# A change to a kernel

A Trainium2 kernel in raw Bass. Each change is traced through the code before it is run; then its result is given, and at the end why.

## The inputs

From the reference program:

~~~python
kernel_name = 'mk_gnn_preln_d4_gnn_r32_32d014'
~~~

The reference program's inputs, by name, type and shape:

~~~text
x: float32 [3125, 128]
src: int32 [50000]
dst: int32 [50000]
edge_type_474: int32 [50000]
edge_weight1: float32 [50000, 1]
L0_gnn_q_w0: float32 [128, 128]
L0_gnn_q_b0: float32 [128]
L0_gnn_k_w0: float32 [128, 128]
L0_gnn_k_b0: float32 [128]
L0_gnn_v_w0: float32 [128, 128]
L0_gnn_v_b0: float32 [128]
L0_gnn_s_w0: float32 [128, 128]
L0_gnn_s_b0: float32 [128]
L0_gnn_q_w1: float32 [128, 128]
L0_gnn_q_b1: float32 [128]
L0_gnn_k_w1: float32 [128, 128]
L0_gnn_k_b1: float32 [128]
L0_gnn_v_w1: float32 [128, 128]
L0_gnn_v_b1: float32 [128]
L0_gnn_s_w1: float32 [128, 128]
L0_gnn_s_b1: float32 [128]
L1_gnn_W1: float32 [128, 128]
L1_gnn_att_src1: float32 [1, 128]
L1_gnn_att_dst1: float32 [1, 128]
L1_gnn_b1: float32 [128]
L1_gnn_W2: float32 [128, 128]
L1_gnn_att_src2: float32 [1, 128]
L1_gnn_att_dst2: float32 [1, 128]
L1_gnn_b2: float32 [128]
L2_gnn_W_qkv: float32 [384, 128]
L2_gnn_W_out: float32 [128, 128]
L3_gnn_rel_emb: float32 [475, 128]
L3_gnn_w_edge: float32 [128, 128]
L3_gnn_w_node: float32 [128, 128]
L3_gnn_w_comp: float32 [128, 128]
~~~

## The kernel

This version passes the check below. Parts that the changes do not touch are left out, as marked.

~~~python
import concourse.bass as bass
from concourse import mybir
from contextlib import ExitStack
N, D, E = 3125, 128, 50000
P = 128
NTL = -(-N // P)
# ... lines 7 to 21 stand in the diff
    ("gat", 1, 128, 132, True, "dst"),
    ("gat", 1, 128, 132, True, "dst"),
# ... lines 24 to 26 left out
def done(count):
    return count + 1 + CR
def build(nc, a, out):
    f32, bf16, i32 = mybir.dt.float32, mybir.dt.bfloat16, mybir.dt.int32
    ALU = mybir.AluOpType
    ACT = mybir.ActivationFunctionType
    X = mybir.AxisListType.X
    rec_dram = {k: nc.dram_tensor(f"rec_{k}", (P * TILES, 4), i32).ap() for k in ("dst", "src")}
    table = [nc.dram_tensor(f"table_{n}", (NPAD, l[3]), f32).ap() for n, l in enumerate(LAYERS)]
    with ExitStack() as ctx:
        def sb(name, shape, dt=f32, c=ctx):
            return c.enter_context(nc.sbuf_tensor(name, shape, dt))
        def sem(name):
            return ctx.enter_context(nc.semaphore(name))
        ident = sb("ident", [P, P])
        ident_bf = sb("ident_bf", [P, P], bf16)
        big_ident = sb("big_ident", [P, P], bf16)
        iota_row = sb("iota_row", [P, P])
# ... lines 45 to 51 stand in the diff
        s_chain = sem("s_chain")
        s_npb = sem("s_npb")
# ... lines 54 to 59 left out
        with ExitStack() as part:
            def sp_(name, shape, dt=f32):
                return sb(name, shape, dt, part)
# ... lines 63 to 73 stand in the diff
            offs = sp_("offs", [EP, NTL])
            tc_i = sp_("tc_i", [P, NTL], i32)
            tc_f = sp_("tc_f", [P, NTL])
            te_f = sp_("te_f", [P, NTL])
            pos_f = sp_("pos_f", [EP, EC])
            pos_i = sp_("pos_i", [EP, EC], i32)
            lo_i = sp_("lo_i", [EP, EC], i32)
# ... lines 81 to 87 stand in the diff
            st_rec = sp_("st_rec", [EP, 2, SB, 4], i32)
            ps_before = part.enter_context(nc.psum_tensor("ps_before", [P, NTL], f32))
            ps_total = part.enter_context(nc.psum_tensor("ps_total", [P, NTL], f32))
# ... lines 91 to 93 left out
            def _(sp):
# ... lines 95 to 101 left out
                sp.wait_ge(s_scat[1], 2 * (EC // (2 * SB)) * SB * 16)
# ... lines 103 to 106 left out
            def _(pool):
                nc.gpsimd.iota(iota_row[:], [[1, P]], base=0, channel_multiplier=0,
# ... lines 109 to 115 stand in the diff
                pool.wait_ge(s_const, 5)
                nc.gpsimd.memset(fill[:, :, 1:2], 2 * P).then_inc(s_const, 1)
                nc.gpsimd.affine_select(out=ident[:], in_=ones_row[:], compare_op=ALU.is_equal, fill=0.0, base=0,
                                        pattern=[[-1, P]], channel_multiplier=1).then_inc(s_const, 1)
                nc.gpsimd.affine_select(out=before[:], in_=ones_row[:], compare_op=ALU.is_gt, fill=0.0, base=0,
                                        pattern=[[1, P]], channel_multiplier=-1).then_inc(s_const, 1)
                pool.wait_ge(s_fill, 32)
                for q, k in enumerate(("dst", "src")):
                    pool.wait_ge(s_pos, q + 1)
                    half = EC // (2 * SB)
                    def scatter(m, h, reused):
                        if reused:
                            pool.wait_ge(s_scat[h], m * (SB * 16) + q * half * SB * 16)
                        cols = bass.ds(m * (2 * SB) + h * SB, SB)
# ... lines 130 to 133 left out
                        for c in range(SB):
                            nc.gpsimd.indirect_dma_start(
                                out=rec_dram[k][:, :],
                                out_offset=bass.IndirectOffsetOnAxis(ap=st_idx[:, h, c:c + 1], axis=0),
# ... lines 138 to 144 left out
            def _(pe):
# ... lines 146 to 150 left out
            def _(dve):
                count = [0]
                def link(ins):
                    count[0] += 1
                    ins.then_inc(s_chain, 1)
                    dve.wait_ge(s_chain, count[0])
# ... lines 157 to 162 left out
                for q, k in enumerate(("dst", "src")):
                    key, other = keys[:, col[k], :], keys[:, 1 - col[k], :]
# ... lines 165 to 175 left out
                                                      0.0, ALU.add, ALU.max))
                    link(nc.vector.tensor_copy(last[:, 1:NTL + 1], cum[:, :, EC - 1]))
# ... lines 178 to 190 stand in the diff
                    link(nc.vector.tensor_tensor(cum[:], cum[:], offs[:].unsqueeze(2).broadcast_to([EP, NTL, EC]),
                                                 ALU.add))
# ... lines 193 to 195 left out
                    link(nc.vector.tensor_scalar(lo_i[:], pos_i[:], P - 1, None, ALU.bitwise_and))
                    link(nc.vector.tensor_scalar(hi_i[:], pos_i[:], 7, None, ALU.logical_shift_right))
# ... lines 198 to 205 stand in the diff
                dve.wait_ge(s_rec, 32)
                for k in ("dst", "src"):
                    link(nc.vector.tensor_copy(local[k][:], rec[k][:, :, 1]))
        HEAD = {n: l[1] for n, l in enumerate(LAYERS)}
        WMAX = 3 * (P + 1)
        XN = sb("XN", [P, NTL, D])
        HN = sb("HN", [P, NTL, D])
        QN = sb("QN", [P, NTL, D])
        SK = sb("SK", [P, NTL, D + 4])
        ARENA = sb("ARENA", [P, NTL * 136 + NTL * 256])
        MX = sb("MX", [P, NTL, 8])
# ... lines 217 to 226 left out
        HS = sb("HS", [P, 2, 3, P])
        HT = sb("HT", [P, 2, 3, P])
        idx = sb("idx", [P, UN, BT], i32)
# ... lines 230 to 238 stand in the diff
        ST = sb("ST", [96, 2, P], bf16)
# ... lines 240 to 251 stand in the diff
        ps_oht = psum[2]
        ps_me = psum[3]
        ps_st = psum[3]
        ps_sb = psum[4:6]
        ps_ct = psum[6:8]
        ps_ht = psum[0:2]
        ps_pj = psum[4:6]
# ... lines 259 to 261 left out
        S = {n: sem(n) for n in names}
        gathered = [sem(f"gathered{k}") for k in range(UN)]
# ... lines 264 to 277 left out
        s_end = sem("s_end")
# ... lines 279 to 284 stand in the diff
        KV = ARENA[:, NTL * 136:NTL * 136 + NTL * 256].rearrange("p (t c) -> p t c", t=NTL)
        def gb(l):
# ... lines 287 to 313 stand in the diff
            n_in = 0
# ... lines 315 to 328 left out
            for l, (kind, _, _, width, _, _) in enumerate(LAYERS):
                sp.wait_ge(s_tw, l + 1)
                src = {"conv": KV, "qkv": KV, "gat": SK[:], "kg": HN[:]}[kind]
# ... lines 332 to 339 left out
        def _(pool):
# ... lines 341 to 353 left out
            def h_tile(t):
                return HN[:, bass.ds(t, 1), :]
# ... lines 356 to 382 stand in the diff
        def _(act):
# ... lines 384 to 386 left out
            def evacuate_ht(j, par, parts=1):
                act.wait_ge(s_htps, j + 3)
                act.wait_ge(s_pj, j + 1)
                nc.scalar.activation(HT[:, par, 0:parts, :],
                                     ps_ht[par][:, 0:parts * P].rearrange("p (a b) -> p a b", a=parts),
                                     ACT.Copy).then_inc(s_ht, 1)
            def node_tiles(base, parts=1):
# ... lines 394 to 396 left out
                evacuate_ht(base + NTL - 1, 0, parts)
# ... lines 398 to 435 stand in the diff
            node_tiles(NTL)
# ... lines 437 to 462 left out
            nc.scalar.activation(PR[:, 0, 0:3, :], ps_pj[0][:, 0:3 * P].rearrange("p (a b) -> p a b", a=3),
# ... lines 464 to 470 stand in the diff
                for i in range(parts):
                    last = nc.tensor.transpose(ps_ht[par][:, i * P:(i + 1) * P], HS[:, par, i, :], ident[:])
                last.then_inc(s_htps, 1)
                pe.wait_ge(s_ht, j + 3)
                pe.wait_ge(s_pjr, j + 1)
                for i in range(parts):
                    last = nc.tensor.matmul(ps_pj[par][:, i * P:i * P + width], HT[:, par, i, :], w(i),
                                            start=True, stop=True)
                last.then_inc(s_pj, 1)
            def node_tiles(base, w, parts, width):
# ... lines 481 to 483 left out
                node_tile(base + NTL - 1, 0, w, parts, width)
# ... lines 485 to 496 stand in the diff
                    for t in range(BT):
                        last = nc.tensor.transpose(ps_oht[:, t * P:(t + 1) * P], OH[:, k, t, :], ident[:])
# ... lines 499 to 569 stand in the diff
                softmax_layer(q)
            node_tiles(5 * NTL, lambda i: WOUT[:], 1, D)
            softmax_layer(5)
# ... lines 573 to 579 stand in the diff
                ins.then_inc(s_node, 1)
                dve.wait_ge(s_node, count[0])
# ... lines 582 to 607 left out
            def normalised_heads(l, guard_add):
# ... lines 609 to 625 left out
                else:
                    for i in range(h):
                        link(nc.vector.tensor_tensor(s[:, :, i, 0:c], s[:, :, i, 0:c], over(NW[:, :, i]), ALU.mult))
# ... lines 629 to 649 stand in the diff
                        nc.vector.tensor_tensor(PR[:, 0], qe, g[:, :, 0:D], ALU.mult).then_inc(S["prod_ready"], 1)
                        dve.wait_ge(S["prod_ready"], done(gb(l) + n))
                        nc.vector.tensor_reduce(SC[:, par, :, :].rearrange("p t h -> p (t h)"),
                                                PR[:, 0].rearrange("p t (h c) -> p (t h) c", h=h),
                                                X, ALU.add).then_inc(S["s_ready"], 1)
                    elif kind == "gat":
                        nc.vector.tensor_tensor(PR[:, 0, :, 0:1], qe[:, :, 0:1], g[:, :, D:D + 1],
                                                ALU.add).then_inc(S["prod_ready"], 1)
                        dve.wait_ge(S["prod_ready"], done(gb(l) + n))
                        nc.vector.scalar_tensor_tensor(s, PR[:, 0, :, 0:1], 0.2, PR[:, 0, :, 0:1],
                                                       ALU.mult, ALU.max).then_inc(S["s_ready"], 1)
                    else:
                        nc.vector.tensor_tensor(PR[:, 0], qe, g[:, :, D:2 * D], ALU.mult)
                        nc.vector.tensor_tensor(PR[:, 1], qe, g[:, :, 0:D], ALU.mult).then_inc(S["prod_ready"], 1)
                        dve.wait_ge(S["prod_ready"], done(gb(l) + n))
                        nc.vector.tensor_reduce(SC[:, par, :, 0], PR[:, 0], X, ALU.add)
                        nc.vector.tensor_reduce(SC[:, par, :, 1], PR[:, 1], X, ALU.add).then_inc(S["pair_ready"], 1)
# ... lines 667 to 672 stand in the diff
                        r = SR[:, par, 0:BT * h].rearrange("p (t h) -> p t h", h=h)
                        nc.vector.tensor_copy(s3[:, :, 0:h], s).then_inc(S["hi_ready"], 1)
                        dve.wait_ge(S["hi_ready"], done(mb(l) + n))
                        nc.vector.tensor_tensor(r, s, s3[:, :, 0:h], ALU.subtract).then_inc(S["rem_ready"], 1)
                        dve.wait_ge(S["rem_ready"], done(2 * (mb(l) + n)))
                        nc.vector.tensor_copy(s3[:, :, h:2 * h], r).then_inc(S["rem_ready"], 1)
                        dve.wait_ge(S["rem_ready"], done(2 * (mb(l) + n) + 1))
                        nc.vector.tensor_tensor(s3[:, :, 2 * h:3 * h], r, s3[:, :, h:2 * h],
                                                ALU.subtract).then_inc(S["s3_ready"], 1)
# ... lines 682 to 722 stand in the diff
                                wv[:, t, :, c:c + 1].broadcast_to([P, h, c]), ALU.mult)
                    elif h == 1:
# ... lines 725 to 779 stand in the diff
                link(nc.vector.memset(MX[:], -BIG))
            for s in S.values():
                dve.sem_inc(s, CR)
            dve.sem_inc(s_ht, 2)
            dve.sem_inc(s_htps, 2)
            dve.sem_inc(s_pj, 2)
# ... lines 786 to 884 left out
        for kind in ("W4", "B4"):
# ... lines 886 to 900 left out
~~~

## The check

Each version is built for the chip and then run in the instruction-level simulator with its race detector on. The run must end, and the outputs must be finite and agree with the reference within bounds. A version can fail by a data race, a semaphore race, a deadlock, NaN or inf, wrong values, a read of memory that it has not written, or a refusal by the build. The simulator fills memory that was never written with NaN and refuses most reads of bytes that still belong to an earlier tile. The race detector takes semaphore waits and drains, with what follows from them, as order. Queue order serves between TensorE's matmuls and transposes, except in the row-tile case below; on another engine it does not order a compute instruction's write after an earlier compute instruction's read, whatever the distance. It also counts as data races, when nothing orders them, two engines on one PSUM bank and 32-partition quadrant, reads included; two matmuls from different row tiles of one tiling mode into one bank and quadrant; and two Pool instructions in which different Q7 cores both read or both write the same 16 partitions, the cores being counted from each operand's start partition. A wait on an engine's compute instruction covers its earlier compute instructions. Most reads of SBUF or PSUM bytes last written under another tensor's name are refused, padding included.

## Change 1, to the kernel above

~~~diff
--- before.py
+++ after.py
@@ -7,15 +7,18 @@
 TAIL = N - (NTL - 1) * P
 NPAD = NTL * P
 EP, EC = 125, 400
-TILES = 416
 BT = 4
-NB = TILES // BT
+SLOTS = BT * P
+NB = (E + NTL * (SLOTS - 1)) // SLOTS
+TILES = NB * BT
 UN = 4
+LOOPS = (NB - 3) // UN
 BIG = float(2.0 ** 100)
 TINY = 1e-30
 CR = 8
 NREL = 475
-assert EP * EC == E and TILES % (BT * UN) == 0 and TILES >= (E + NTL * (P - 1)) // P
+SHIFT = SLOTS.bit_length() - 1
+assert EP * EC == E and SLOTS == 1 << SHIFT and NB - 1 - LOOPS * UN >= 2
 LAYERS = [
     ("conv", 8, 16, 256, True, "dst"),
     ("conv", 8, 16, 256, True, "dst"),
@@ -45,7 +48,7 @@
         ones_row = sb("ones_row", [P, P])
         rec = {k: sb(f"rec_sb_{k}", [P, TILES, 4], i32) for k in ("dst", "src")}
         local = {k: sb(f"local_{k}", [P, TILES]) for k in ("dst", "src")}
-        gid = {k: sb(f"gid_{k}", [P, TILES], i32) for k in ("dst", "src")}
+        gid = {k: sb(f"gid_{k}", [P, NB], i32) for k in ("dst", "src")}
         s_const = sem("s_const")
         s_load = sem("s_load")
         s_fill = sem("s_fill")
@@ -63,11 +66,11 @@
             keys = sp_("keys", [EP, 3, EC], i32)
             cum = sp_("cum", [EP, NTL, EC])
             hot = sp_("hot", [EP, NTL, EC])
-            cmp = sp_("cmp", [P, TILES, NTL])
+            cmp = sp_("cmp", [P, NB, NTL])
             bin_i = sp_("bin_i", [EP, EC], i32)
             bin_f = sp_("bin_f", [EP, EC])
             iota_bin = sp_("iota_bin", [P, NTL])
-            iota_tile = sp_("iota_tile", [P, TILES])
+            iota_batch = sp_("iota_batch", [P, NB])
             before = sp_("before", [P, P])
             last = sp_("last", [EP, NTL + 1])
             n_bin = sp_("n_bin", [EP, NTL])
@@ -81,7 +84,7 @@
             hi_i = sp_("hi_i", [EP, EC], i32)
             addr = {k: sp_(f"addr_{k}", [EP, EC], i32) for k in ("dst", "src")}
             recs = {k: sp_(f"recs_{k}", [EP, EC, 4], i32) for k in ("dst", "src")}
-            gid_f = sp_("gid_f", [P, TILES])
+            gid_f = sp_("gid_f", [P, NB])
             fill = sp_("fill", [P, TILES, 4], i32)
             SB = 8
             st_idx = sp_("st_idx", [EP, 2, SB], i32)
@@ -109,7 +112,7 @@
                                allow_small_or_imprecise_dtypes=True).then_inc(s_const, 1)
                 nc.gpsimd.iota(iota_bin[:], [[1, NTL]], base=0, channel_multiplier=0,
                                allow_small_or_imprecise_dtypes=True).then_inc(s_const, 1)
-                nc.gpsimd.iota(iota_tile[:], [[1, TILES]], base=0, channel_multiplier=0,
+                nc.gpsimd.iota(iota_batch[:], [[1, NB]], base=0, channel_multiplier=0,
                                allow_small_or_imprecise_dtypes=True).then_inc(s_const, 1)
                 nc.gpsimd.memset(ones_row[:], 1.0).then_inc(s_const, 1)
                 nc.gpsimd.memset(fill[:], 0).then_inc(s_const, 1)
@@ -178,13 +181,13 @@
                     nc.vector.tensor_tensor(n_bin[:], last[:, 1:NTL + 1], last[:, 0:NTL],
                                             ALU.subtract).then_inc(s_npb, 1)
                     dve.wait_ge(s_cnt, q + 1)
-                    link(nc.vector.tensor_scalar(tc_f[:], ps_total[:], float(P - 1), None, ALU.add))
+                    link(nc.vector.tensor_scalar(tc_f[:], ps_total[:], float(SLOTS - 1), None, ALU.add))
                     link(nc.vector.tensor_copy(tc_i[:], tc_f[:]))
-                    link(nc.vector.tensor_scalar(tc_i[:], tc_i[:], 7, None, ALU.logical_shift_right))
+                    link(nc.vector.tensor_scalar(tc_i[:], tc_i[:], SHIFT, None, ALU.logical_shift_right))
                     link(nc.vector.tensor_copy(tc_f[:], tc_i[:]))
                     link(nc.vector.tensor_tensor_scan(te_f[:], tc_f[:], tc_f[:], 0.0, ALU.add, ALU.max))
                     link(nc.vector.tensor_tensor(tc_f[:], te_f[:], tc_f[:], ALU.subtract))
-                    link(nc.vector.scalar_tensor_tensor(offs[:], tc_f[0:EP], float(P), ps_before[0:EP, :],
+                    link(nc.vector.scalar_tensor_tensor(offs[:], tc_f[0:EP], float(SLOTS), ps_before[0:EP, :],
                                                         ALU.mult, ALU.add))
                     link(nc.vector.tensor_tensor(offs[:], offs[:], last[:, 0:NTL], ALU.subtract))
                     link(nc.vector.tensor_scalar(offs[:], offs[:], -1.0, None, ALU.add))
@@ -198,8 +201,8 @@
                     nc.vector.scalar_tensor_tensor(addr[k][:], lo_i[:], float(TILES), hi_i[:],
                                                    ALU.mult, ALU.add).then_inc(s_pos, 1)
                     link(nc.vector.tensor_tensor(
-                        cmp[:], iota_tile[:].unsqueeze(2).broadcast_to([P, TILES, NTL]),
-                        te_f[:].unsqueeze(1).broadcast_to([P, TILES, NTL]), ALU.is_ge))
+                        cmp[:], iota_batch[:].unsqueeze(2).broadcast_to([P, NB, NTL]),
+                        te_f[:].unsqueeze(1).broadcast_to([P, NB, NTL]), ALU.is_ge))
                     link(nc.vector.tensor_reduce(gid_f[:], cmp[:], X, ALU.add))
                     link(nc.vector.tensor_scalar(gid_f[:], gid_f[:], float(NTL - 1), None, ALU.min))
                     link(nc.vector.tensor_copy(gid[k][:], gid_f[:]))
@@ -230,9 +233,10 @@
         idx_rel = sb("idx_rel", [P, UN, BT], i32)
         gat_buf = sb("gat_buf", [P, UN, BT, 256])
         OH = sb("OH", [P, UN, BT, P])
-        OHT = sb("OHT", [P, 2, BT, P])
-        NM = sb("NM", [P, 2, BT, P], bf16)
+        OHT = sb("OHT", [P, UN, BT, P])
+        NM = sb("NM", [P, UN, BT, P], bf16)
         PR = sb("PR", [P, 2, BT, D])
+        UR = sb("UR", [P, BT, D])
         SC = sb("SC", [P, 2, BT, 8])
         SR = sb("SR", [P, 2, BT * 8])
         S3 = sb("S3", [P, 2, BT * 24], bf16)
@@ -240,12 +244,12 @@
         SEL = {h: sb(f"SEL{h}", [BT * 3 * h, BT, h, P], bf16) for h in (8, 3, 1)}
         RT = {h: sb(f"RT{h}", [BT * 3 * h, BT, h]) for h in (8, 3, 1)}
         RE = {h: sb(f"RE{h}", [BT * 3 * h, 3, BT, h]) for h in (8, 3, 1)}
-        MS = sb("MS", [P, BT, 8])
-        MT = sb("MT", [P, 2, BT, 8])
-        CA = sb("CA", [P, 2, BT, 8])
-        CO = sb("CO", [P, 2, BT, 8])
+        MS = sb("MS", [P, 2, 8])
+        MT = sb("MT", [P, 2, 8])
+        CA = sb("CA", [P, 2, 8])
+        CO = sb("CO", [P, 2, 8])
         SU = sb("SU", [P, 2, BT, 8])
-        WV = sb("WV", [P, 2, BT, WMAX])
+        WV = sb("WV", [P, 2, BT * WMAX])
         SUMR = sb("SUMR", [P, 2, D])
         psum = [ctx.enter_context(nc.psum_tensor(f"bank{n}", [P, 512], f32)) for n in range(8)]
         ps_qe = psum[0:2]
@@ -279,6 +283,9 @@
         s_th = sem("s_th")
         s_out = sem("s_out")
         block = ctx.enter_context(nc.Block())
+        def weights_of(l, par):
+            h, c = LAYERS[l][1], LAYERS[l][2]
+            return WV[:, par, 0:BT * h * (c + 1)].rearrange("p (t h c) -> p t h c", t=BT, h=h)
         def acc(l):
             h, c = LAYERS[l][1], LAYERS[l][2]
             return ARENA[:, 0:NTL * h * (c + 1)].rearrange("p (t h c) -> p t h c", t=NTL, h=h)
@@ -287,27 +294,28 @@
             return l * NB
         def mb(l):
             return sum(NB for x in LAYERS[:l] if x[4])
-        def halves(l):
-            return 2 if LAYERS[l][1] == 8 else 1
         def sbb(l):
-            return sum(TILES * halves(i) for i in range(l) if LAYERS[i][4])
+            return sum(NB * x[1] for x in LAYERS[:l] if x[4])
         def gathers(l):
             return 2 if LAYERS[l][0] == "kg" else 1
-        def gbase(l):
-            return sum(gathers(i) for i in range(l)) * (NB // UN) * BT * 16
-        def arrived(l, q):
-            return gbase(l) + (q + 1) * (gathers(l) * BT * 16)
+        def arrived(l, q, k):
+            before = sum(gathers(i) for i in range(l)) * len(range(k, NB, UN)) * BT * 16
+            return before + (q + 1) * (gathers(l) * BT * 16)
+        def following(n, q, k, by):
+            return n + by, (q + (k + by) // UN if q is not None else None), (k + by) % UN
         def steps(eng, body):
-            with eng.Fori(0, (NB - UN) // UN) as m:
+            with eng.Fori(0, LOOPS) as m:
                 for j in range(UN):
-                    n = m * UN + (j + 1)
-                    body(n, m + (j + 1) // UN, (j + 1) % UN)
-            for n in range(NB - UN + 1, NB):
+                    body(m * UN + (j + 1), m + (j + 1) // UN, (j + 1) % UN)
+            for n in range(LOOPS * UN + 1, NB):
                 body(n, n // UN, n % UN)
+        def exists(n, by):
+            return by <= NB - 1 - LOOPS * UN if not isinstance(n, int) else 0 <= n + by < NB
         def cols(n):
             return bass.ds(n * BT, BT)
         def groups(eng, regs, l, n):
-            eng.load(regs, gid[LAYERS[l][5]][0:1, cols(n)])
+            at_ = bass.ds(n, len(regs))
+            eng.load(regs, gid[LAYERS[l][5]][0:1, at_])
             return [eng.snap(r, min_val=0, max_val=NTL - 1) for r in regs]
         @block.sync
         def _(sp):
@@ -356,27 +364,30 @@
             for l, (kind, _, _, width, _, key) in enumerate(LAYERS):
                 node_tiles(l, h_tile, 1)
                 pool.wait_ge(s_td, 16 * (l + 1))
+                def gather(n, k):
+                    pool.wait_ge(S["wv_ready"], done(gb(l) + n - UN))
+                    nc.gpsimd.tensor_copy(idx[:, k, :], rec[key][:, cols(n), 0]).then_inc(S["idx_ready"], 1)
+                    if kind == "kg":
+                        nc.gpsimd.tensor_copy(idx_rel[:, k, :], rec[key][:, cols(n), 2]).then_inc(S["rel_ready"], 1)
+                        pool.wait_ge(S["rel_ready"], done(n))
+                        pool.sem_inc(S["gather_issued"], 1)
+                    pool.wait_ge(S["idx_ready"], done(gb(l) + n))
+                    pool.sem_inc(S["gather_issued"], 1)
+                    for t in range(BT):
+                        nc.gpsimd.indirect_dma_start(
+                            out=gat_buf[:, k, t, 0:width], out_offset=None, in_=table[l][:, :],
+                            in_offset=bass.IndirectOffsetOnAxis(ap=idx[:, k, t:t + 1], axis=0),
+                        ).then_inc(gathered[k], 16)
+                        if kind == "kg":
+                            nc.gpsimd.indirect_dma_start(
+                                out=gat_buf[:, k, t, D:2 * D], out_offset=None, in_=a["L3_gnn_rel_emb"][:, :],
+                                in_offset=bass.IndirectOffsetOnAxis(ap=idx_rel[:, k, t:t + 1], axis=0),
+                            ).then_inc(gathered[k], 16)
                 with pool.Fori(0, NB // UN) as m:
                     for k in range(UN):
-                        n = m * UN + k
-                        pool.wait_ge(S["wv_ready"], done(gb(l) + n - UN))
-                        nc.gpsimd.tensor_copy(idx[:, k, :], rec[key][:, cols(n), 0]).then_inc(S["idx_ready"], 1)
-                        if kind == "kg":
-                            nc.gpsimd.tensor_copy(idx_rel[:, k, :], rec[key][:, cols(n), 2]).then_inc(S["rel_ready"], 1)
-                            pool.wait_ge(S["rel_ready"], done(n))
-                            pool.sem_inc(S["gather_issued"], 1)
-                        pool.wait_ge(S["idx_ready"], done(gb(l) + n))
-                        pool.sem_inc(S["gather_issued"], 1)
-                        for t in range(BT):
-                            nc.gpsimd.indirect_dma_start(
-                                out=gat_buf[:, k, t, 0:width], out_offset=None, in_=table[l][:, :],
-                                in_offset=bass.IndirectOffsetOnAxis(ap=idx[:, k, t:t + 1], axis=0),
-                            ).then_inc(gathered[k], 16)
-                            if kind == "kg":
-                                nc.gpsimd.indirect_dma_start(
-                                    out=gat_buf[:, k, t, D:2 * D], out_offset=None, in_=a["L3_gnn_rel_emb"][:, :],
-                                    in_offset=bass.IndirectOffsetOnAxis(ap=idx_rel[:, k, t:t + 1], axis=0),
-                                ).then_inc(gathered[k], 16)
+                        gather(m * UN + k, k)
+                for n in range(NB // UN * UN, NB):
+                    gather(n, n % UN)
             a5 = acc(5)
             node_tiles(6, lambda t: a5[:, bass.ds(t, 1), :, 0:D].rearrange("p a h d -> p (a h) d"), 3)
         @block.scalar
@@ -398,38 +409,39 @@
             def softmax_layer(l):
                 kind, h, c, width, has_max, key = LAYERS[l]
                 def transposed_onehots(n, q, k):
-                    par = k % 2
                     act.wait_ge(S["ohtps_ready"], done(gb(l) + n))
                     if has_max:
-                        act.wait_ge(S["me_ready"], done(mb(l) + n - 2))
-                    act.wait_ge(S["qe_ready"], done(gb(l) + n - 2))
+                        act.wait_ge(S["me_ready"], done(mb(l) + n - UN))
+                    act.wait_ge(S["qe_ready"], done(gb(l) + n - UN))
                     v = ps_oht[:].rearrange("p (t e) -> p t e", t=BT)
-                    nc.scalar.activation(OHT[:, par], v, ACT.Copy).then_inc(S["oht_ready"], 1)
-                    nc.scalar.activation(NM[:, par], v, ACT.Copy, bias=-1.0).then_inc(S["nm_ready"], 1)
+                    nc.scalar.activation(OHT[:, k], v, ACT.Copy).then_inc(S["oht_ready"], 1)
+                    nc.scalar.activation(NM[:, k], v, ACT.Copy, bias=-1.0).then_inc(S["nm_ready"], 1)
                 def scores_transposed(n, q, k):
-                    if not has_max:
-                        return
                     rows = BT * 3 * h
                     act.wait_ge(S["stps_ready"], done(mb(l) + n))
                     nc.scalar.activation(ST[0:rows, k % 2, :],
                                          ps_st[0:rows, 128:192].bitcast(bf16), ACT.Copy).then_inc(S["st_ready"], 1)
                 def exponentials(n, q, k):
                     par = k % 2
+                    act.wait_ge(S["ct_ready"], done(gb(l) + n - 2))
+                    if has_max:
+                        act.wait_ge(S["ca_ready"], done(mb(l) + n))
+                        nc.scalar.activation(CO[:, par, 0:h], CA[:, par, 0:h], ACT.Exp).then_inc(S["co_ready"], 1)
                     act.wait_ge(S["sub_ready"], done(gb(l) + n))
-                    act.wait_ge(S["ct_ready"], done((gb(l) + n - 1) * BT - 1))
-                    if has_max:
-                        act.wait_ge(S["ca_ready"], done((mb(l) + n + 1) * BT - 1))
-                        nc.scalar.activation(CO[:, par, :, 0:h], CA[:, par, :, 0:h], ACT.Exp).then_inc(S["co_ready"], 1)
-                    w = WV[:, par, :, 0:h * (c + 1)].rearrange("p t (h c) -> p t h c", h=h)
-                    nc.scalar.activation(w[:, :, :, c], SU[:, par, :, 0:h], ACT.Exp).then_inc(S["a_ready"], 1)
-                def step(n, q, k, more=True):
-                    scores_transposed(n, q, k)
-                    if more:
-                        transposed_onehots(n + 1, q + (k + 1) // UN, (k + 1) % UN)
+                    nc.scalar.activation(weights_of(l, par)[:, :, :, c], SU[:, par, :, 0:h],
+                                         ACT.Exp).then_inc(S["a_ready"], 1)
+                def step(n, q, k):
+                    if has_max and exists(n, 1):
+                        scores_transposed(*following(n, q, k, 1))
+                    if exists(n, 2):
+                        transposed_onehots(*following(n, q, k, 2))
                     exponentials(n, q, k)
                 transposed_onehots(0, 0, 0)
+                transposed_onehots(1, 0, 1)
+                if has_max:
+                    scores_transposed(0, 0, 0)
                 step(0, 0, 0)
-                steps(act, lambda n, q, k: step(n, q, k, not (isinstance(n, int) and n == NB - 1)))
+                steps(act, step)
             node_sqrt(0)
             node_tiles(0)
             softmax_layer(0)
@@ -464,7 +476,7 @@
                                  ACT.Tanh).then_inc(s_th, 1)
         @block.tensor
         def _(pe):
-            regs = [pe.alloc_register(f"pe_group{t}") for t in range(BT)]
+            regs = [pe.alloc_register("pe_group")]
             def node_tile(j, par, w, parts, width):
                 pe.wait_ge(s_hs, j + 1)
                 pe.wait_ge(s_ht, j + 1)
@@ -485,12 +497,8 @@
             def softmax_layer(l):
                 kind, h, c, width, has_max, key = LAYERS[l]
                 w = h * (c + 1)
-                slots = 4 if w <= 256 else 2
-                per_bank = slots // 2
                 expand = {"conv": QN, "qkv": QN, "gat": AD, "kg": HN}[kind]
                 ew = 1 if kind == "gat" else D
-                nh = halves(l)
-                hp = h // nh
                 def onehots_transposed(n, q, k):
                     pe.wait_ge(S["oh_ready"], done(gb(l) + n))
                     pe.wait_ge(S["nm_ready"], done(gb(l) + n - 1))
@@ -499,71 +507,71 @@
                     last.then_inc(S["ohtps_ready"], 1)
                 def expansion(n, q, k):
                     par = k % 2
-                    gs = groups(pe, regs, l, n)
+                    g, = groups(pe, regs, l, n)
                     pe.wait_ge(S["oht_ready"], done(gb(l) + n))
                     pe.wait_ge(S["prod_ready"], done(gb(l) + n - 2))
                     for t in range(BT):
-                        last = nc.tensor.matmul(ps_qe[par][:, t * P:t * P + ew], OHT[:, par, t, :],
-                                                expand[:, bass.ds(gs[t], 1), :].rearrange("p a d -> p (a d)"),
+                        last = nc.tensor.matmul(ps_qe[par][:, t * P:t * P + ew], OHT[:, k, t, :],
+                                                expand[:, bass.ds(g, 1), :].rearrange("p a d -> p (a d)"),
                                                 start=True, stop=True)
                     last.then_inc(S["qe_ready"], 1)
                 def parts_transposed(n, q, k):
-                    if has_max:
-                        pe.wait_ge(S["s3_ready"], done(mb(l) + n))
-                        nc.tensor.transpose(ps_st[0:96, 128:192].bitcast(bf16), S3[:, k % 2, :],
-                                            ident_bf[:]).then_inc(S["stps_ready"], 1)
-                def masked_scores(n, q, k):
-                    if not has_max:
-                        return
-                    par, rows = k % 2, BT * 3 * h
-                    pe.wait_ge(S["st_ready"], done(mb(l) + n))
-                    pe.wait_ge(S["nm_ready"], done(gb(l) + n))
+                    pe.wait_ge(S["s3_ready"], done(mb(l) + n))
+                    nc.tensor.transpose(ps_st[0:96, 128:192].bitcast(bf16), S3[:, k % 2, :],
+                                        ident_bf[:]).then_inc(S["stps_ready"], 1)
+                def masked_scores(n, k, heads):
+                    rows = BT * 3 * h
+                    if 0 in heads:
+                        pe.wait_ge(S["st_ready"], done(mb(l) + n))
+                        pe.wait_ge(S["nm_ready"], done(gb(l) + n))
+                    for i in heads:
+                        pe.wait_ge(S["sb_read"], done(sbb(l) + n * h + i - 2))
+                        bank = ps_sb[(n * h + i) % 2 if isinstance(n, int) else (k * h + i) % 2]
+                        nc.tensor.matmul(bank[:], big_ident[:], NM[:, k].rearrange("p t e -> p (t e)"),
+                                         start=True, stop=False)
+                        for t in range(BT):
+                            last = nc.tensor.matmul(bank[:, t * P:(t + 1) * P], SEL[h][0:rows, t, i, :],
+                                                    ST[0:rows, k % 2, :], start=False, stop=(t == BT - 1))
+                        last.then_inc(S["sb_ready"], 1)
+                def maxima_expanded(n, q, k):
+                    par = k % 2
+                    pe.wait_ge(S["mt_ready"], done(mb(l) + n))
                     for t in range(BT):
-                        for g in range(nh):
-                            u = t * nh + g
-                            pe.wait_ge(S["sb_read"], done(sbb(l) + n * (BT * nh) + u - 2))
-                            bank = ps_sb[u % 2]
-                            nc.tensor.matmul(bank[:, 0:hp * P], big_ident[:],
-                                             NM[:, par, t, :].unsqueeze(1).broadcast_to([P, hp, P]),
-                                             start=True, stop=False)
-                            for i in range(hp):
-                                last = nc.tensor.matmul(bank[:, i * P:(i + 1) * P], SEL[h][0:rows, t, g * hp + i, :],
-                                                        ST[0:rows, par, :], start=False, stop=(i == hp - 1))
-                            last.then_inc(S["sb_ready"], 1)
-                def maxima_expanded(n, q, k):
-                    if has_max:
-                        par = k % 2
-                        pe.wait_ge(S["mt_ready"], done((mb(l) + n + 1) * BT - 1))
-                        for t in range(BT):
-                            last = nc.tensor.matmul(ps_me[:, par * 32 + t * 8:par * 32 + t * 8 + h],
-                                                    OHT[:, par, t, :], MT[:, par, t, 0:h], start=True, stop=True)
-                        last.then_inc(S["me_ready"], 1)
-                def sums(n, q, k):
+                        last = nc.tensor.matmul(ps_me[:, t * 8:t * 8 + h], OHT[:, k, t, :], MT[:, par, 0:h],
+                                                start=True, stop=True)
+                    last.then_inc(S["me_ready"], 1)
+                def sums(n, k):
                     par = k % 2
                     pe.wait_ge(S["wv_ready"], done(gb(l) + n))
+                    pe.wait_ge(S["acc_ready"], done(gb(l) + n - 2))
                     for t in range(BT):
-                        if t % per_bank == 0:
-                            pe.wait_ge(S["acc_ready"], done((gb(l) + n) * BT + t + per_bank - 1 - slots))
-                        s = t % slots
-                        dst = ps_ct[s // 2][:, (s % 2) * 256:(s % 2) * 256 + w] if slots == 4 else ps_ct[s][:, 0:w]
-                        nc.tensor.matmul(dst, OH[:, k, t, :], WV[:, par, t, 0:w],
-                                         start=True, stop=True).then_inc(S["ct_ready"], 1)
-                def step(n, q, k, more=True):
-                    parts_transposed(n, q, k)
-                    if more:
-                        onehots_transposed(n + 1, q + (k + 1) // UN, (k + 1) % UN)
-                    masked_scores(n, q, k)
-                    if not (isinstance(n, int) and n == 0):
-                        sums(n - 1, None, (k - 1) % UN)
-                    maxima_expanded(n, q, k)
-                    if more:
-                        expansion(n + 1, q + (k + 1) // UN, (k + 1) % UN)
+                        last = nc.tensor.matmul(ps_ct[par][:, 0:w], OH[:, k, t, :], WV[:, par, t * w:(t + 1) * w],
+                                                start=(t == 0), stop=(t == BT - 1))
+                    last.then_inc(S["ct_ready"], 1)
+                def step(n, q, k):
+                    if has_max:
+                        masked_scores(n, k, range(0, min(h, 2)))
+                        if exists(n, 1):
+                            parts_transposed(*following(n, q, k, 1))
+                    if exists(n, -1):
+                        sums(n - 1, (k - 1) % UN)
+                    if exists(n, 2):
+                        onehots_transposed(*following(n, q, k, 2))
+                    if has_max:
+                        masked_scores(n, k, range(2, h))
+                        maxima_expanded(n, q, k)
+                    if exists(n, 2):
+                        expansion(*following(n, q, k, 2))
                 onehots_transposed(0, 0, 0)
+                onehots_transposed(1, 0, 1)
                 pe.wait_ge(s_start, l + 1)
                 expansion(0, 0, 0)
+                expansion(1, 0, 1)
+                if has_max:
+                    parts_transposed(0, 0, 0)
                 step(0, 0, 0)
-                steps(pe, lambda n, q, k: step(n, q, k, not (isinstance(n, int) and n == NB - 1)))
-                sums(NB - 1, None, (NB - 1) % UN)
+                steps(pe, step)
+                sums(NB - 1, (NB - 1) % UN)
             pe.wait_ge(s_w, N_W)
             for q, (w, width) in enumerate(((W4[0], 512), (W4[1], 512), (WG[0], 128), (WG[1], 128), (WQKV, 384))):
                 node_tiles(q * NTL, lambda i, w=w, width=width: w[:, 0:width], 1, width)
@@ -573,7 +581,7 @@
             node_tiles(6 * NTL, lambda i: WKG[:, i, :], 3, P)
         @block.vector
         def _(dve):
-            regs = [dve.alloc_register(f"dve_group{t}") for t in range(BT)]
+            regs = [dve.alloc_register(f"dve_group{t}") for t in range(2)]
             count = [0]
             def link(ins):
                 count[0] += 1
@@ -629,21 +637,21 @@
             def softmax_layer(l):
                 kind, h, c, width, has_max, key = LAYERS[l]
                 w = h * (c + 1)
-                slots = 4 if w <= 256 else 2
-                per_bank = slots // 2
-                nh = halves(l)
-                hp = h // nh
                 sums = acc(l)
-                def onehots(n, q, k):
+                def onehots(n, k):
                     nc.vector.tensor_tensor(
                         OH[:, k], iota_row[:].unsqueeze(1).broadcast_to([P, BT, P]),
                         local[key][:, cols(n)].unsqueeze(2).broadcast_to([P, BT, P]),
                         ALU.is_equal).then_inc(S["oh_ready"], 1)
-                def scores(n, q, k):
+                def scores(n, q, k, meanwhile):
                     par = k % 2
                     s = SC[:, par, :, 0:h]
+                    todo = list(meanwhile)
+                    def other():
+                        if todo:
+                            todo.pop(0)()
                     dve.wait_ge(S["qe_ready"], done(gb(l) + n))
-                    dve.wait_ge(gathered[k], arrived(l, q))
+                    dve.wait_ge(gathered[k], arrived(l, q, k))
                     qe = ps_qe[par][:].rearrange("p (t d) -> p t d", t=BT)
                     g = gat_buf[:, k]
                     if kind in ("conv", "qkv"):
@@ -667,6 +675,7 @@
                         dve.wait_ge(S["pair_ready"], done(n))
                         nc.vector.tensor_tensor(SC[:, par, :, 2], SC[:, par, :, 0], SC[:, par, :, 1],
                                                 ALU.add).then_inc(S["s_ready"], 1)
+                    other()
                     dve.wait_ge(S["s_ready"], done(gb(l) + n))
                     if has_max:
                         s3 = S3[:, par, 0:BT * 3 * h].rearrange("p (t r) -> p t r", t=BT)
@@ -682,41 +691,42 @@
                     else:
                         nc.vector.tensor_scalar(SU[:, par, :, 0:h], s, -10.0, 10.0, ALU.max,
                                                 ALU.min).then_inc(S["sub_ready"], 1)
-                def maxima(n, q, k, gs):
+                    while todo:
+                        other()
+                def maxima(n, k, group):
                     par = k % 2
-                    for t in range(BT):
-                        tile_ = (mb(l) + n) * BT + t
-                        for g in range(nh):
-                            u = t * nh + g
-                            dve.wait_ge(S["sb_ready"], done(sbb(l) + n * (BT * nh) + u))
-                            nc.vector.tensor_reduce(
-                                MS[:, t, g * hp:(g + 1) * hp],
-                                ps_sb[u % 2][:, 0:hp * P].rearrange("p (h e) -> p h e", h=hp),
-                                X, ALU.max).then_inc(S["sb_read"], 1)
-                        m_old = MX[:, bass.ds(gs[t], 1), 0:h].rearrange("p a h -> p (a h)")
-                        dve.wait_ge(S["sb_read"], done(sbb(l) + n * (BT * nh) + t * nh + nh - 1))
-                        dve.wait_ge(S["m_ready"], done(tile_ - 1))
-                        nc.vector.tensor_tensor(MT[:, par, t, 0:h], m_old, MS[:, t, 0:h],
-                                                ALU.max).then_inc(S["mt_ready"], 1)
-                        dve.wait_ge(S["mt_ready"], done(tile_))
-                        nc.vector.tensor_tensor(CA[:, par, t, 0:h], m_old, MT[:, par, t, 0:h],
-                                                ALU.subtract).then_inc(S["ca_ready"], 1)
-                        dve.wait_ge(S["ca_ready"], done(tile_))
-                        nc.vector.tensor_tensor(m_old, MT[:, par, t, 0:h], MS[:, t, 0:h], ALU.max).then_inc(S["m_ready"], 1)
-                def below_maximum(n, q, k):
+                    for i in range(h):
+                        dve.wait_ge(S["sb_ready"], done(sbb(l) + n * h + i))
+                        bank = ps_sb[(n * h + i) % 2 if isinstance(n, int) else (k * h + i) % 2]
+                        nc.vector.tensor_reduce(MS[:, par, i:i + 1], bank[:], X, ALU.max).then_inc(S["sb_read"], 1)
+                    m_old = MX[:, bass.ds(group, 1), 0:h].rearrange("p a h -> p (a h)")
+                    dve.wait_ge(S["sb_read"], done(sbb(l) + (n + 1) * h - 1))
+                    dve.wait_ge(S["m_ready"], done(mb(l) + n - 1))
+                    nc.vector.tensor_tensor(MT[:, par, 0:h], m_old, MS[:, par, 0:h], ALU.max).then_inc(S["mt_ready"], 1)
+                    dve.wait_ge(S["mt_ready"], done(mb(l) + n))
+                    nc.vector.tensor_tensor(CA[:, par, 0:h], m_old, MT[:, par, 0:h],
+                                            ALU.subtract).then_inc(S["ca_ready"], 1)
+                def keep_maxima(n, k, group):
+                    par = k % 2
+                    m_old = MX[:, bass.ds(group, 1), 0:h].rearrange("p a h -> p (a h)")
+                    dve.wait_ge(S["ca_ready"], done(mb(l) + n))
+                    nc.vector.tensor_tensor(m_old, MT[:, par, 0:h], MS[:, par, 0:h], ALU.max).then_inc(S["m_ready"], 1)
+                def below_maximum(n, k, meanwhile):
                     par = k % 2
                     su = SU[:, par, :, 0:h]
-                    me = ps_me[:, par * 32:(par + 1) * 32].rearrange("p (t h) -> p t h", t=BT)[:, :, 0:h]
+                    me = ps_me[:, 0:32].rearrange("p (t h) -> p t h", t=BT)[:, :, 0:h]
                     dve.wait_ge(S["me_ready"], done(mb(l) + n))
                     nc.vector.tensor_tensor(su, SC[:, par, :, 0:h], me, ALU.subtract).then_inc(S["dif_ready"], 1)
+                    meanwhile()
                     dve.wait_ge(S["dif_ready"], done(mb(l) + n))
                     nc.vector.tensor_scalar(su, su, 0.0, None, ALU.min).then_inc(S["sub_ready"], 1)
                 def weighted(n, k):
                     par = k % 2
                     dve.wait_ge(S["a_ready"], done(gb(l) + n))
                     g = gat_buf[:, k]
-                    wv = WV[:, par, :, 0:w].rearrange("p t (h c) -> p t h c", h=h)
+                    wv = weights_of(l, par)
                     if h == 8:
+                        flat = wv.rearrange("p t h c -> p (t h) c")
                         for t in range(BT):
                             last = nc.vector.tensor_tensor(
                                 wv[:, t, :, 0:c], g[:, t, D:2 * D].rearrange("p (h c) -> p h c", h=h),
@@ -725,55 +735,75 @@
                         last = nc.vector.tensor_tensor(wv[:, :, 0, 0:c], g[:, :, 0:D],
                                                        wv[:, :, 0, c:c + 1].broadcast_to([P, BT, c]), ALU.mult)
                     else:
-                        nc.vector.tensor_tensor(PR[:, 0], g[:, :, 0:D], g[:, :, D:2 * D],
+                        nc.vector.tensor_tensor(UR[:], g[:, :, 0:D], g[:, :, D:2 * D],
                                                 ALU.add).then_inc(S["ur_ready"], 1)
-                        dve.wait_ge(S["ur_ready"], done(n))
-                        for i, rows in enumerate((g[:, :, D:2 * D], g[:, :, 0:D], PR[:, 0])):
+                        for i, rows in enumerate((g[:, :, D:2 * D], g[:, :, 0:D], UR[:])):
+                            if i == 2:
+                                dve.wait_ge(S["ur_ready"], done(n))
                             last = nc.vector.tensor_tensor(wv[:, :, i, 0:c], rows,
                                                            wv[:, :, i, c:c + 1].broadcast_to([P, BT, c]), ALU.mult)
                     last.then_inc(S["wv_ready"], 1)
-                def add_up(n, k, gs):
+                def rescale(n, k, group):
+                    if has_max and h == 8:
+                        total = sums[:, bass.ds(group, 1)].rearrange("p a h c -> p (a h) c")
+                        dve.wait_ge(S["acc_ready"], done(gb(l) + n - 1))
+                        dve.wait_ge(S["co_ready"], done(mb(l) + n))
+                        nc.vector.tensor_tensor(total, total,
+                                                CO[:, k % 2, :].unsqueeze(2).broadcast_to([P, h, c + 1]),
+                                                ALU.mult).then_inc(S["scaled"], 1)
+                def add_up(n, k, group):
                     par = k % 2
-                    for t in range(BT):
-                        tile_ = (gb(l) + n) * BT + t
-                        s = t % slots
-                        ct = ps_ct[s // 2][:, (s % 2) * 256:(s % 2) * 256 + w] if slots == 4 else ps_ct[s][:, 0:w]
-                        total = sums[:, bass.ds(gs[t], 1)].rearrange("p a h c -> p (a h) c")
-                        dve.wait_ge(S["acc_ready"], done(tile_ - 1))
+                    total = sums[:, bass.ds(group, 1)].rearrange("p a h c -> p (a h) c")
+                    ct = ps_ct[par][:, 0:w].rearrange("p (h c) -> p h c", h=h)
+                    dve.wait_ge(S["acc_ready"], done(gb(l) + n - 1))
+                    dve.wait_ge(S["ct_ready"], done(gb(l) + n))
+                    if h == 8:
                         if has_max:
-                            dve.wait_ge(S["co_ready"], done(mb(l) + n))
-                        if has_max and h == 8:
-                            nc.vector.tensor_tensor(total, total, CO[:, par, t, :].unsqueeze(2).broadcast_to([P, h, c + 1]),
-                                                    ALU.mult).then_inc(S["scaled"], 1)
-                            dve.wait_ge(S["scaled"], done(tile_))
-                        dve.wait_ge(S["ct_ready"], done(tile_ + per_bank - 1 - t % per_bank))
-                        ctv = ct.rearrange("p (h c) -> p h c", h=h)
-                        if h == 8:
-                            last = nc.vector.tensor_tensor(total, total, ctv, ALU.add)
-                        else:
-                            for i in range(h):
-                                last = nc.vector.scalar_tensor_tensor(total[:, i, :], total[:, i, :],
-                                                                      CO[:, par, t, i:i + 1], ctv[:, i, :],
-                                                                      ALU.mult, ALU.add)
-                        last.then_inc(S["acc_ready"], 1)
-                def step(n, q, k, more=True, previous=True):
-                    scores(n, q, k)
-                    if more:
-                        onehots(n + 1, None, (k + 1) % UN)
-                    if previous:
-                        weighted(n - 1, (k - 1) % UN)
+                            dve.wait_ge(S["scaled"], done(gb(l) + n))
+                        last = nc.vector.tensor_tensor(total, total, ct, ALU.add)
+                    else:
+                        dve.wait_ge(S["co_ready"], done(mb(l) + n))
+                        for i in range(h):
+                            last = nc.vector.scalar_tensor_tensor(total[:, i, :], total[:, i, :],
+                                                                  CO[:, par, i:i + 1], ct[:, i, :],
+                                                                  ALU.mult, ALU.add)
+                    last.then_inc(S["acc_ready"], 1)
+                def step(n, q, k):
+                    now = before = None
+                    if exists(n, -1):
+                        before, now = groups(dve, regs, l, n - 1)
+                    else:
+                        now, _ = groups(dve, regs, l, n)
+                    others = []
+                    if exists(n, 2):
+                        others.append(lambda: onehots(n + 2, (k + 2) % UN))
+                    if exists(n, -1):
+                        others.append(lambda: weighted(n - 1, (k - 1) % UN))
+                    if exists(n, 1):
+                        scores(*following(n, q, k, 1), others)
+                    else:
+                        for other in others:
+                            other()
                     if has_max:
-                        maxima(n, q, k, groups(dve, regs, l, n))
-                    if previous:
-                        add_up(n - 1, (k - 1) % UN, groups(dve, regs, l, n - 1))
+                        maxima(n, k, now)
+                    if exists(n, -1):
+                        rescale(n - 1, (k - 1) % UN, before)
                     if has_max:
-                        below_maximum(n, q, k)
-                onehots(0, 0, 0)
-                step(0, 0, 0, previous=False)
-                steps(dve, lambda n, q, k: step(n, q, k, not (isinstance(n, int) and n == NB - 1)))
-                weighted(NB - 1, (NB - 1) % UN)
-                add_up(NB - 1, (NB - 1) % UN, groups(dve, regs, l, NB - 1))
-                dve.wait_ge(S["acc_ready"], done(gb(l + 1) * BT - 1))
+                        keep_maxima(n, k, now)
+                        below_maximum(n, k, lambda: add_up(n - 1, (k - 1) % UN, before) if exists(n, -1) else None)
+                    elif exists(n, -1):
+                        add_up(n - 1, (k - 1) % UN, before)
+                onehots(0, 0)
+                onehots(1, 1)
+                scores(0, 0, 0, [])
+                step(0, 0, 0)
+                steps(dve, step)
+                k = (NB - 1) % UN
+                weighted(NB - 1, k)
+                _, g = groups(dve, regs, l, NB - 2)
+                rescale(NB - 1, k, g)
+                add_up(NB - 1, k, g)
+                dve.wait_ge(S["acc_ready"], done(gb(l + 1) - 1))
                 dve.sem_inc(s_end, 1)
             def clear(l):
                 link(nc.vector.memset(acc(l), 0.0))
~~~

### Trace

1. The diff in order.
   - Constants: SLOTS=512, NB=(50000+25·511)//512=122, TILES=488, LOOPS=119//4=29, SHIFT=9.
   - `gid`, `cmp`, `gid_f` and `iota_batch` are now per batch, and bins are padded to 512.
   - OHT and NM get UN slots. UR is new. MS, MT, CA and CO are per batch with two parities. WV is flat, read through `weights_of`.
   - Helpers `sbb`, `arrived`, `following`, `steps`, `exists` and `groups` change.
   - Pool: `gather` is a function, with a tail of two.
   - ACT: `scores_transposed` runs one batch ahead and `transposed_onehots` two ahead.
   - PE: `parts_transposed` one ahead, one-hots and expansion two ahead, a whole-batch mask bank per head, sums accumulated in ps_ct[par].
   - DVE: `scores` one ahead, with maxima, rescale, keep, below and add_up per batch.

2. Loop counts. `steps` covers n=1..116 in the hardware loop and 117..121 in the tail. For a symbolic n, `exists(n,2)` tests 2 <= 122-1-116 = 5, which is true, and n+2 is at most 118. In the tail, n=120 has no n+2 and n=121 has no n+1. The last `groups` call loads columns 120 and 121 of 122. No index leaves its buffer.

3. NB=122 is not a multiple of UN=4. Do slots break at a layer change? `arrived` uses len(range(k,122,4)), which is 31 for k=0,1 and 30 for k=2,3, matching Pool's 30 full rounds plus n=120,121. A wait such as `done(gb(l) + n - UN)` at n=0 names batch 118, while slot 0 was last used by 120. For OHT and NM, ACT first waits `ohtps_ready` of the new batch. That transpose is issued on PE after the previous layer's last reads, and a wait on an engine's compute instruction covers its earlier compute instructions. For Pool, `pool.wait_ge(s_td, 16 * (l + 1))` comes first; its producer chain is only partly printed. Parity of ps_sb and ps_ct carries over because 122 and 122·h are even.

4. Binning. (count+511)>>9 gives batches per bin, offsets are scaled by 512, and `cmp` compares the batch number with the running ends. Each batch has one group. Bound: at most 122 batches, 488 tiles. The position split stays at 128 slots per tile, which agrees with cols(n)=4n..4n+3.

5. Deadlock question, middle trip n. PE's first masked heads need `st_ready(n)`, from ACT step n-1. `parts_transposed(n+1)` needs `s3_ready(n+1)`, from DVE `scores(n+1)` at the start of step n, which needs `qe_ready(n+1)` from PE step n-1. `sums(n-1)` needs `wv_ready(n-1)`, which follows `a_ready(n-1)` from ACT step n-1. `onehots_transposed(n+2)` needs `oh_ready(n+2)`, already issued by DVE before maxima. DVE `maxima(n)` then gets its heads, PE gets `mt_ready(n)`, and DVE gets `me_ready(n)`. `add_up(n-1)` needs `ct_ready(n-1)`, issued earlier in PE step n. No cycle appears. At n=0 the prologues supply batches 0 and 1.

6. SBUF reuse.
   - OH[(n+2)%4] was last read by `sums(n-2)`; DVE waited `ct_ready(n-2)` in `add_up` during step n-1.
   - ST[(n+1)%2] was last read by `masked_scores(n-1)`; `stps_ready(n+1)` is issued after it on PE.
   - S3 of n+1 overwrites n-1, whose transpose precedes the `sb_ready(n-1)` already waited.
   - CO of n overwrites n-2; `ca_ready(n)` comes after `add_up(n-2)` on DVE.
   - WV of n overwrites n-2 behind `ct_ready(n-2)`.
   - UR is written under its own name and read behind `ur_ready`.

7. Accumulation in ps_ct[par]: start only at t=0, four matmuls, one zero region, `acc_ready(n-2)` waited first. In ps_sb, the 512-column mask matmul starts the bank and the SEL matmuls add into it. The Trainium skill says a first_mm clears the bits of the whole bank on the quadrants it writes, here all four, so the one start per bank is sound.

8. Bank 3: `ps_me = psum[3]` and `ps_st = psum[3]`. The me columns 0..31 and the st columns 128..191 share one bank and quadrants 0–2 (rows 0–95). Users are PE `parts_transposed` and `maxima_expanded`, ACT `scores_transposed`, and DVE `below_maximum`. Formerly `parts_transposed(n)`, then `masked_scores(n)` with `pe.wait_ge(S["st_ready"], done(mb(l) + n))`, then `maxima_expanded(n)`: ACT's read was finished before the me write. Is it still?

9. New PE order in step n: masked heads 0,1 (wait `st_ready(n)`), `parts_transposed(n+1)`, sums(n-1), one-hots(n+2), heads 2.., `maxima_expanded(n)`. ACT's read for n+1 is released by `stps_ready(n+1)` and reported by `st_ready(n+1)`. PE waits for `st_ready(n+1)` only in step n+1.

10. Is there an indirect path before `maxima_expanded(n)`? ACT step n starts with `scores_transposed(n+1)`, so any wait on a later ACT increment would serve.
    - sums: `wv_ready(n-1)`, via `a_ready(n-1)`, ACT step n-1.
    - `onehots_transposed(n+2)`: `nm_ready(n+1)`, ACT step n-1 (prologue when n=0).
    - heads: `sb_read`, DVE.
    - `mt_ready(n)`: DVE waits `sb_ready(n)`, `m_ready(n-1)` and earlier; its ACT waits reach only `a_ready(n-1)`.
    - `expansion(n+2)` waits `oht_ready(n+2)`, which is late enough on ACT but stands after `maxima_expanded(n)`.

    Nothing closes it.

11. First trip, layer 0, n=0. PE transposes batch 1 into bank 3. ACT may read rows 0–95 any time after. PE passes `nm_ready(1)` from the prologue, does heads 2..7, waits `mt_ready(0)` and writes bank 3 columns 0..31 on all partitions. ACT's read of batch 1 and this write are unordered. DVE's subtraction from `ps_me` after `me_ready(0)` is likewise unordered with ACT's read. The skill's PSUM page says a different address in the same bank and quadrant still collides, reads against reads included.

12. The other direction closes: `parts_transposed(n+2)` waits `s3_ready(n+2)`, written by DVE after `below_maximum(n)`.

13. The other banks are quieter. Bank 2's next transpose waits `nm_ready` of the batch before, ACT's last read there. ps_qe[par] waits `prod_ready(n)`, and ps_sb waits `sb_read` two heads back.

14. Forecast: bank 3 lost the wait that kept ACT's read of the transposed scores apart from the expanded maxima. It is met in the first step of the first layer with maxima. The heads between make overlap in time unlikely, but the detector goes by waits, and none orders the pair. A data race is expected before any wrong value.

Verdict before the run: it fails with a data race (chance of passing: 8 in 100).

### Result

The version failed with a data race.

~~~text
PsumBankConflict: PSUM bank conflict (core 0): PE WRITE(bank3) and the earlier Activation READ(bank3) both use PSUM bank 3, partitions 0-31, and nothing orders them: the earlier instruction is Activation instruction #32 and engine PE is only synchronized with Activation instructions through #31.
Prior Instruction I-1940 : ACT Activation wait:S[stps_ready]>=10 out=[dt.bfloat16@ST_set+128:[[256, 96], [1, 128]]] in=[dt.bfloat16@bank3_set+256:[[1024, 96], [1, 128]], 0, 1, 0] func=ActivationFunctionType.Copy  update:S[st_ready]++1
Current Instruction I-3074 :  PE Matmult wait:S[mt_ready]>=9 out=[dt.float32@bank3_set:[[512, 128], [1, 8]]] in=[dt.float32@MT_set:[[16, 128], [1, 8]], dt.float32@OHT_set:[[2048, 128], [1, 128]]] start_tensor_calc=True stop_tensor_calc=True tile_size=(128, 128) tile_position=(0, 0) 
~~~

## Trying a fix

Steps 8 to 11 found it. `mt_ready>=9` is `done(0)`, the expanded maxima of batch 0; `stps_ready>=10` is `done(1)`, ACT's read of batch 1, its instruction #32, while PE is ordered only through #31. A second printed slip: `scores(n + 1)` writes `SU` before `weighted(n - 1)` waits `a_ready`.

~~~diff
--- before.py
+++ after.py
@@ -536,4 +536,6 @@
                 def maxima_expanded(n, q, k):
                     par = k % 2
+                    if exists(n, 1):
+                        pe.wait_ge(S["st_ready"], done(mb(l) + n + 1))
                     pe.wait_ge(S["mt_ready"], done(mb(l) + n))
                     for t in range(BT):
@@ -690,4 +692,5 @@
                                                 ALU.subtract).then_inc(S["s3_ready"], 1)
                     else:
+                        dve.wait_ge(S["a_ready"], done(gb(l) + n - 2))
                         nc.vector.tensor_scalar(SU[:, par, :, 0:h], s, -10.0, 10.0, ALU.max,
                                                 ALU.min).then_inc(S["sub_ready"], 1)
~~~

`st_ready` of batch n+1 now precedes the expanded maxima, and `me_ready` carries that order to DVE's read. ACT raises it at the start of its step n, needing only the transpose already issued, so no cycle arises. In a layer without maxima, `a_ready(n-2)` orders ACT's read before DVE rewrites that parity of `SU`; `weighted` needs it next anyway. At layer 0 both counts are covered by CR. A fault in left-out lines is the main remaining risk. Chance of passing: 82 in 100.

The patched version passed the check.

The pass confirms that the two waits together satisfy the detector; it was not run on a chip. The `st_ready` wait puts ACT's copy out of bank 3 before the expansion and so cures the reported fault. No run tested either hunk alone. "At layer 0 both counts are covered by CR" is off: layer 0 has maxima and never issues the `a_ready` wait, and its first `st_ready` count is `done(1)` = 10, above the CR of 8, so ACT's own increments must meet it. By the printed code, running `while todo:` before the `SU` write would serve too; it was not run.

## Why change 1 failed

The rule is in the message and in the Trainium skill's PSUM page: two engines on one bank and quadrant collide even at disjoint columns. Before the change, `masked_scores(n)` waited `st_ready` for the very transpose that stood in bank 3, and only then came `maxima_expanded(n)`.

The second fault falls under another rule: a buffer half may be rewritten only behind a wait that covers the other engine's last read. In a layer without maxima, `SU` has two halves, and ACT's `exponentials` may still be reading the one that `scores` fills two batches later.

A chip could be harmed by the bank 3 pair: the PSUM page describes an error, and mostly wrong data for the reader, when the two overlap in time. No run shows whether they overlap.

The trace in hindsight. Steps 8 to 11 decided it: the shared bank, the `st_ready(n+1)` wait that falls only in step n+1, and the first trip, whose batch numbers the message confirms.

Recounted: 62775//512 = 122, 119//4 = 29, `exists` bound 5, round counts 31 and 30, and the parity of 122·h. Step 6 left out SU. In a layer without maxima no printed wait orders ACT's read for batch n-1 before DVE's write for batch n+1, except at n=120, where no `onehots(n + 2)` is left and `weighted(119)` runs before the write. The failing run stopped in layer 0, before any such layer, so that fault is read from the code and no run reported it.

Step 3's `s_td` chain rests on left-out lines. Step 14's "make overlap in time unlikely" is a guess, and layers with h=1 have no heads between. Step 11's second pair, DVE's read of `ps_me` against ACT's read, was not reported by itself; in the patched version PE's wait comes before `me_ready`, so it is ordered as well. The pass of the patched version supports the closures in steps 3 to 7, 12 and 13 for the simulator only.

To carry over. When a software pipeline moves a PSUM producer a batch earlier, list every tile that shares its bank and a 32-partition quadrant, and check that waits still order each pair of accesses there by different engines, disjoint columns included. Do the same for each SBUF half whose writer moved ahead of the wait that covered its last reader.
